# A change to a kernel

A Trainium2 kernel in Tile for eight cores. Each change is traced through the code before it is run; then its result is given, and at the end why.

## The inputs

From the reference program:

~~~python
kernel_name = 'mk_cond_resid_d2_seqx_r2_b13ec0'
~~~

The reference program's inputs, by name, type and shape, before any split over the cores:

~~~text
x: bfloat16 [8, 1024, 512]
cond_512: bfloat16 [8, 256]
L0_cond_weight: bfloat16 [512, 512]
L0_cond_bias: bfloat16 [512]
L0_cond_affine_w: bfloat16 [512, 256]
L0_cond_affine_b: bfloat16 [512]
L1_cond_k_aff_w: bfloat16 [512, 256]
L1_cond_k_aff_b: bfloat16 [512]
L1_cond_k_w: bfloat16 [512, 512]
L1_cond_k_b: bfloat16 [512]
L1_cond_o_aff_w: bfloat16 [512, 256]
L1_cond_o_aff_b: bfloat16 [512]
L1_cond_o_w: bfloat16 [512, 512]
L1_cond_o_b: bfloat16 [512]
~~~

## The kernel

This version passes the check below.

~~~python
import math
from contextlib import ExitStack
from concourse import mybir
from concourse.libnrt import PhysicalAddress, get_dma_mask_from_physical, logical_to_physical_core_id
from concourse.masks import make_identity
F32 = mybir.dt.float32
BF16 = mybir.dt.bfloat16
ACT = mybir.ActivationFunctionType
ALU = mybir.AluOpType
AX = mybir.AxisListType.X
P = 128
B, L, C, H, D = 8, 1024, 512, 16, 32
CT = C // P
CH = 256
NCH = L // CH
NB = 32
ALL = ("core_a", "core_b", "hbm")
SCALE = 1.0 / math.sqrt(D)
BIG = 30000.0
def input_shard_spec():
    return {"x": (ALL, None, None), "cond_512": (ALL, None)}
def kernel(tc, ins, outs):
    nc = tc.nc
    out = outs[0]
    x, cond = ins["x"], ins["cond_512"]
    Ws = [ins["L0_cond_weight"], ins["L1_cond_k_w"], ins["L1_cond_o_w"]]
    As = [ins["L0_cond_affine_w"], ins["L1_cond_k_aff_w"], ins["L1_cond_o_aff_w"]]
    vecs = [ins["L0_cond_affine_b"], ins["L0_cond_bias"], ins["L1_cond_k_aff_b"], ins["L1_cond_o_aff_b"]]
    k_b, o_b = ins["L1_cond_k_b"], ins["L1_cond_o_b"]
    with ExitStack() as st:
        const = st.enter_context(tc.tile_pool(name="const", bufs=1))
        work = st.enter_context(tc.tile_pool(name="work", bufs=2))
        rcv = st.enter_context(tc.tile_pool(name="rcv", bufs=1))
        psT = st.enter_context(tc.psum_pool(name="psT", bufs=2))
        psS = st.enter_context(tc.psum_pool(name="psS", bufs=2))
        psO = st.enter_context(tc.psum_pool(name="psO", bufs=1))
        oall = [const.tile([P, 4, CH], BF16, name=f"oall{n}") for n in range(NCH)]
        with tc.manual_schedule():
            body(tc, nc, const, work, psT, psS, psO, oall, x, cond, Ws, As, vecs, k_b, o_b)
        ev = [rcv.tile([P, B, 4, CH], BF16, name=f"ev{n}") for n in range(NCH)]
        pid = nc.sync.partition_id()
        with tc.collective(replica_groups=[list(range(8))], shared_outs=[e[:] for e in ev], sems=NCH) as cc:
            for arm in tc.SwitchCoreId([mybir.EngineType.Pool]):
                rank = arm.logical % 8
                first = arm.logical - rank
                phys = [logical_to_physical_core_id(first + r, arm.node_id_4, trn_type="TRN2") for r in range(8)]
                pa = PhysicalAddress.from_phys(phys[0])
                masks = [get_dma_mask_from_physical(ps, phys[0]) for ps in phys]
                total = sum(bin(m).count("1") for m in masks)
                for n in range(NCH):
                    cc.remote_dma(ev[n][:, rank], oall[n][:], remote_sem=cc.sems[n], pid=pa.pnc,
                                  routing_id=pa.rid, dma_engine_mask=masks[rank])
                if rank == 0:
                    for n in range(NCH):
                        cc.wait_inc(cc.sems[n], total, acquire=[ev[n][:]])
            with tc.If(pid == 0):
                for n in range(NCH):
                    for c in range(4):
                        for g in range(2):
                            t0 = CH * n + 64 * c
                            nc.sync.dma_start(
                                out=out[:, t0:t0 + 64, 256 * g:256 * g + 256].rearrange("b t o -> t b o"),
                                in_=ev[n][64 * g:64 * g + 64, :, c, :])
def body(tc, nc, const, work, psT, psS, psO, oall, x, cond, Ws, As, vecs, k_b, o_b):
    def tile(shape, dt, name):
        return const.tile(shape, dt, name=name)
    aff = [tile([P, CT, 256], BF16, f"aff{i}") for i in range(3)]
    Wn = [tile([P, CT, C], BF16, f"Wn{i}") for i in range(3)]
    xs = tile([P, 8, C], BF16, "xs")
    wbc = tile([P, 256], BF16, "wbc")
    vrow = tile([16, P], BF16, "vrow")
    krow = tile([16, 4, D], BF16, "krow")
    orow = tile([P, C], BF16, "orow")
    ident = tile([P, P], BF16, "ident")
    ones = tile([P, P], BF16, "ones")
    def ldw(eng, i):
        eng.dma_start(out=Wn[i][:], in_=Ws[i].rearrange("(t p) s -> p t s", p=P))
    def lda(eng, i):
        eng.dma_start(out=aff[i][:], in_=As[i].rearrange("(t p) s -> p t s", p=P))
    def ldv(eng, i):
        eng.dma_start(out=vrow[4 * i:4 * i + 4, :], in_=vecs[i].rearrange("(t p) -> t p", p=P))
    def ldx(eng, n):
        eng.dma_start(out=xs[:, 2 * n:2 * n + 2, :], in_=x[0, CH * n:CH * n + CH, :].rearrange("(t p) c -> p t c", p=P))
    mhalf = tile([P, CT], F32, "mhalf")
    nc.gpsimd.memset(mhalf[:], -0.5)
    nc.vector.memset(ones[:], 1.0)
    nc.vector.memset(orow[:], 0.0)
    make_identity(nc, ident[:])
    nc.sync.dma_start(out=wbc[:], in_=cond[0:1, :].to_broadcast([P, 256]))
    lda(nc.scalar, 0)
    ldv(nc.sync, 0)
    ldw(nc.scalar, 0)
    ldx(nc.sync, 0)
    ldv(nc.sync, 1)
    ldv(nc.sync, 2)
    ldv(nc.sync, 3)
    lda(nc.sync, 1)
    ldw(nc.sync, 1)
    ldx(nc.sync, 1)
    lda(nc.sync, 2)
    ldw(nc.sync, 2)
    ldx(nc.sync, 2)
    ldx(nc.sync, 3)
    for c in range(4):
        nc.sync.dma_start(out=krow[:, c, :], in_=k_b.rearrange("(h d) -> h d", h=H))
        nc.sync.dma_start(out=orow[32 * c:32 * c + 1, :], in_=o_b.rearrange("(a c) -> a c", a=1))
    i16 = tile([P, 16], BF16, "i16")
    blk = tile([P, 8], BF16, "blk")
    mask = tile([P, 2], F32, "mask")
    B16 = tile([P, P], BF16, "B16")
    vcol = tile([P, 16], F32, "vcol")
    kb4 = tile([P, H], F32, "kb4")
    style = tile([P, 3, CT], F32, "style")
    s2 = tile([P, 3, CT], BF16, "s2")
    demod = tile([P, 3, CT], F32, "demod")
    WT = [tile([P, CT, C], BF16, f"WT{i}") for i in range(3)]
    Wo4 = tile([P, 4, CT, C], BF16, "Wo4")
    Z3 = [tile([P, NB, 3, 16], BF16, f"Z{i}") for i in range(2)]
    V = [tile([P, NB, 33], BF16, f"V{i}") for i in range(2)]
    x1T = [tile([P, CT, CH], BF16, f"x1T{n}") for n in range(NCH)]
    gains = [1.0 / 16.0, 1.0, 1.0]
    vofs = [0, 8, 12]
    def do_style(i):
        for t in range(CT):
            junk = work.tile([P, 256], BF16, name="junk")
            nc.vector.tensor_tensor_reduce(
                out=junk[:], in0=aff[i][:, t, :], in1=wbc[:], op0=ALU.mult, op1=ALU.add,
                scale=gains[i], scalar=vcol[:, vofs[i] + t:vofs[i] + t + 1], accum_out=style[:, i, t:t + 1])
        nc.vector.tensor_mul(s2[:, i, :], style[:, i, :], style[:, i, :])
    def transposes(i):
        pt = psO.tile([P, CT, 1024], BF16, name="pO")
        for ct in range(CT):
            for ot in range(CT):
                nc.tensor.transpose(pt[:, ct, ot * P:(ot + 1) * P], Wn[i][:, ot, ct * P:(ct + 1) * P], ident[:])
        return pt
    def squares(i, pt):
        sq = work.tile([P, CT, C], BF16, name="sq")
        for ct in range(CT):
            nc.scalar.activation(sq[:, ct, :], pt[:, ct, 0:512], ACT.Square)
        return sq
    def demods(i, sq):
        pd = psS.tile([P, CT], F32, name="pS")
        for ot in range(CT):
            for ct in range(CT):
                nc.tensor.matmul(pd[:, ot:ot + 1], lhsT=sq[:, ct, ot * P:(ot + 1) * P], rhs=s2[:, i, ct:ct + 1],
                                 start=ct == 0, stop=ct == CT - 1)
        tmp = work.tile([P, CT], F32, name="tmp")
        nc.vector.tensor_scalar(out=tmp[:], in0=pd[:], scalar1=1e-8, scalar2=None, op0=ALU.add)
        nc.gpsimd.tensor_tensor(out=demod[:, i, :], in0=tmp[:], in1=mhalf[:], op=ALU.pow)
    def scaled(i):
        dg = work.tile([P, CT, P], BF16, name="dg")
        for ot in range(CT):
            nc.vector.tensor_scalar(out=dg[:, ot, :], in0=ident[:], scalar1=demod[:, i, ot:ot + 1], scalar2=None,
                                    op0=ALU.mult)
        pt = psO.tile([P, CT, 512], F32, name="pO")
        for ct in range(CT):
            for ot in range(CT):
                nc.tensor.matmul(pt[:, ct, ot * P:(ot + 1) * P], lhsT=Wn[i][:, ot, ct * P:(ct + 1) * P],
                                 rhs=dg[:, ot, :], start=True, stop=True, skip_group_check=True)
            if ct % 2:
                nc.vector.tensor_scalar(out=WT[i][:, ct, :], in0=pt[:, ct, :], scalar1=style[:, i, ct:ct + 1],
                                        scalar2=None, op0=ALU.mult)
            else:
                nc.scalar.activation(WT[i][:, ct, :], pt[:, ct, :], ACT.Copy, scale=style[:, i, ct:ct + 1])
    def xpose(n):
        xT = work.tile([P, CT, CH], BF16, name="xT")
        for j in range(2):
            pt = psT.tile([P, CT, P], BF16, name="pT")
            for ct in range(CT):
                nc.tensor.transpose(pt[:, ct, :], xs[:, 2 * n + j, ct * P:(ct + 1) * P], ident[:])
            nc.scalar.copy(out=xT[:, :, j * P:(j + 1) * P], in_=pt[:])
        return xT
    def l0(n, xT):
        for o2 in range(2):
            ps = psT.tile([P, 2, CH], F32, name="pT")
            y = work.tile([P, 2, CH], BF16, name="y")
            for k in range(2):
                ot = 2 * o2 + k
                for ct in range(CT):
                    nc.tensor.matmul(ps[:, k, :], lhsT=WT[0][:, ct, ot * P:(ot + 1) * P], rhs=xT[:, ct, :],
                                     start=ct == 0, stop=ct == CT - 1)
                nc.scalar.activation(y[:, k, :], ps[:, k, :], ACT.Identity, bias=vcol[:, 4 + ot:5 + ot],
                                     scale=demod[:, 0, ot:ot + 1])
            nc.vector.tensor_scalar(out=y[:], in0=y[:], scalar1=-256.0, scalar2=256.0, op0=ALU.max, op1=ALU.min)
            nc.vector.tensor_add(x1T[n][:, 2 * o2:2 * o2 + 2, :], y[:], xT[:, 2 * o2:2 * o2 + 2, :])
    def khalf(n, hh):
        Z = Z3[n % 2]
        kp = psT.tile([P, 8, 64], F32, name="pT")
        for h8 in range(8):
            h = 8 * hh + h8
            for ct in range(CT):
                for c in range(4):
                    nc.tensor.matmul(kp[32 * c:32 * c + 32, h8, :], lhsT=WT[1][:, ct, 32 * h:32 * h + 32],
                                     rhs=x1T[n][:, ct, 64 * c:64 * c + 64],
                                     start=ct == 0, stop=ct == CT - 1, skip_group_check=True)
        hs = slice(8 * hh, 8 * hh + 8)
        for t in range(2):
            nc.vector.tensor_tensor(out=Z[:, :, 2 * t, hs].rearrange("p b h -> p h b"),
                                    in0=kp[:].rearrange("p h (b t) -> p t h b", t=2)[:, t],
                                    in1=kb4[:, hs].unsqueeze(2).to_broadcast([P, 8, NB]), op=ALU.add)
    def scores(n):
        Z = Z3[n % 2]
        ps = psS.tile([P, NB, 16], F32, name="pS")
        for b in range(NB):
            for t in range(2):
                for c in range(4):
                    s = slice(32 * c, 32 * c + 32)
                    nc.tensor.matmul(ps[s, b, :], lhsT=Z[s, b, t:t + 2, :].rearrange("p a q -> p (a q)"),
                                     rhs=Z[s, b, 2 * t, :], start=b == 0 and t == 0, stop=False, skip_group_check=True)
        nm = work.tile([P, NB], BF16, name="nm")
        nc.vector.tensor_reduce(out=nm[:], in_=ps[:], axis=AX, op=ALU.max, negate=True)
        dm = work.tile([P, NB, 16], BF16, name="dm")
        nc.vector.tensor_tensor(out=dm[:], in0=i16[:].unsqueeze(1).to_broadcast([P, NB, 16]),
                                in1=nm[:].unsqueeze(2).to_broadcast([P, NB, 16]), op=ALU.mult)
        return ps, dm
    def softmax(n, ps, dm):
        Z, Vn = Z3[n % 2], V[n % 2]
        nc.tensor.matmul(ps[:].rearrange("p b q -> p (b q)"), lhsT=B16[:], rhs=dm[:].rearrange("p b q -> p (b q)"),
                         start=False, stop=True, skip_group_check=True)
        pbd = work.tile([P, NB, 2, 16], BF16, name="pbd")
        for t in range(2):
            nc.scalar.activation(pbd[:, :, t, :], ps[:], ACT.Exp, scale=SCALE, bias=mask[:, t:t + 1])
        nc.vector.transpose(out=Vn[:, :, 0:32], in_=Z[:, :, 0:3:2, :])
        return pbd
    def attn(n, pbd):
        Vn = V[n % 2]
        po = psO.tile([P, 4, 512], F32, name="pO")
        for b in range(NB):
            for c in range(4):
                s = slice(32 * c, 32 * c + 32)
                nc.tensor.matmul(po[s, b // 8, 33 * (b % 8):33 * (b % 8) + 33],
                                 lhsT=pbd[s, b, :, :].rearrange("p t q -> p (t q)"), rhs=Vn[s, b, :],
                                 start=True, stop=True, skip_group_check=True)
        av = po[:, :, 0:264].rearrange("p k (b d) -> p k b d", d=33)
        rd = work.tile([P, 4, 8], F32, name="rd")
        nc.vector.reciprocal(rd[:], av[:, :, :, 32])
        an = work.tile([P, 4, 8, D], BF16, name="an")
        nc.vector.tensor_tensor(out=an[:], in0=av[:, :, :, 0:32], in1=rd[:].unsqueeze(3).to_broadcast([P, 4, 8, D]),
                                op=ALU.mult)
        aT = work.tile([P, H, 64], BF16, name="aT")
        nc.vector.transpose(out=aT[:].rearrange("p h (b t) -> p b t h", t=2), in_=an[:].rearrange("p k b d -> p (k b d)"))
        return po, aT
    def oproj(n, po, aT):
        for c in range(4):
            for ft in range(CT):
                g = ft // 2
                o0 = 256 + 128 * (ft % 2)
                nc.tensor.matmul(po[64 * g:64 * g + 64, c, o0:o0 + 128],
                                 lhsT=x1T[n][:, ft, 64 * c:64 * c + 64], rhs=ident[:],
                                 start=ft % 2 == 0, stop=False, skip_group_check=True)
        for c in range(4):
            s = slice(32 * c, 32 * c + 32)
            for g in range(2):
                nc.tensor.matmul(po[64 * g:64 * g + 64, c, 256:512], lhsT=ones[s, 0:64], rhs=orow[s, 256 * g:256 * g + 256],
                                 start=False, stop=False, skip_group_check=True)
        for h in range(H):
            for c in range(4):
                s = slice(32 * c, 32 * c + 32)
                for g in range(2):
                    nc.tensor.matmul(po[64 * g:64 * g + 64, c, 256:512], lhsT=aT[s, h, :],
                                     rhs=Wo4[s, h % 4, h // 4, 256 * g:256 * g + 256],
                                     start=False, stop=h == H - 1, skip_group_check=True)
        nc.scalar.copy(out=oall[n][:], in_=po[:, :, 256:512])
    with nc.allow_low_precision("sums of one 1 and zeros"):
        nc.vector.tensor_reduce(out=i16[:], in_=ident[:].rearrange("p (a q) -> p q a", q=16), axis=AX, op=ALU.add)
        nc.vector.tensor_reduce(out=blk[:], in_=ident[:].rearrange("p (a q) -> p a q", q=16), axis=AX, op=ALU.add)
    nc.vector.tensor_reduce(out=mask[:], in_=blk[:].rearrange("p (a t) -> p t a", t=2), axis=AX, op=ALU.add)
    nc.vector.tensor_scalar(out=mask[:], in0=mask[:], scalar1=-1.0, scalar2=BIG, op0=ALU.add, op1=ALU.mult)
    nc.vector.tensor_copy(out=B16[:].rearrange("p (a q) -> p a q", q=16), in_=blk[:].unsqueeze(2).to_broadcast([P, 8, 16]))
    for i in range(2):
        nc.gpsimd.memset(Z3[i][:, :, 1, :], 0.0)
        nc.gpsimd.memset(V[i][:, :, 32:33], 1.0)
    pt0 = transposes(0)
    pv = psT.tile([P, 16], BF16, name="pT")
    nc.tensor.transpose(pv[:], vrow[:], ident[0:16, 0:16])
    nc.vector.tensor_copy(out=vcol[:], in_=pv[:])
    xT0 = xpose(0)
    do_style(0)
    for ct in range(CT):
        nc.vector.tensor_scalar(out=WT[0][:, ct, :], in0=pt0[:, ct, 0:512], scalar1=style[:, 0, ct:ct + 1],
                                scalar2=None, op0=ALU.mult)
    sq0 = squares(0, pt0)
    demods(0, sq0)
    do_style(1)
    l0(0, xT0)
    pt1 = transposes(1)
    sq1 = squares(1, pt1)
    xT1 = xpose(1)
    demods(1, sq1)
    scaled(1)
    l0(1, xT1)
    pk = psT.tile([P, H], BF16, name="pT")
    nc.tensor.transpose(pk[:], krow[:].rearrange("h c d -> h (c d)"), ident[0:16, 0:16])
    nc.vector.tensor_copy(out=kb4[:], in_=pk[:])
    khalf(0, 0)
    khalf(0, 1)
    do_style(2)
    pt2 = transposes(2)
    sq2 = squares(2, pt2)
    demods(2, sq2)
    scaled(2)
    for c in range(4):
        for r in range(4):
            nc.sync.dma_start(out=Wo4[32 * c:32 * c + 32, r], in_=WT[2][32 * r:32 * r + 32])
    prev = None
    for n in range(NCH):
        ps, dm = scores(n)
        if n + 1 < NCH:
            khalf(n + 1, 0)
        pbd = softmax(n, ps, dm)
        if prev is not None:
            oproj(n - 1, *prev)
        if n + 1 < NCH:
            khalf(n + 1, 1)
        prev = attn(n, pbd)
        if n + 2 < NCH:
            l0(n + 2, xpose(n + 2))
    oproj(NCH - 1, *prev)
~~~

## The check

Each version is built for the chip and then run in the instruction-level simulator with its race detector on. The run must end, and the outputs must be finite and agree with the reference within bounds. A version can fail by a data race, a semaphore race, a deadlock, NaN or inf, wrong values, a read of memory that it has not written, or a refusal by the build. The simulator fills memory that was never written with NaN and refuses most reads of bytes that still belong to an earlier tile. Tile gives a tile its slot at its first write; tiles of one tag take their slots in the order in which the code first writes them, while other ready work may be reordered; a deadlock over slots is found when the kernel is built.

## Change 1, to the kernel above

~~~diff
--- before.py
+++ after.py
@@ -11,9 +11,10 @@
 P = 128
 B, L, C, H, D = 8, 1024, 512, 16, 32
 CT = C // P
-CH = 256
+CH = 512
 NCH = L // CH
-NB = 32
+NS = 4
+NG = 16
 ALL = ("core_a", "core_b", "hbm")
 SCALE = 1.0 / math.sqrt(D)
 BIG = 30000.0
@@ -25,21 +26,22 @@
     x, cond = ins["x"], ins["cond_512"]
     Ws = [ins["L0_cond_weight"], ins["L1_cond_k_w"], ins["L1_cond_o_w"]]
     As = [ins["L0_cond_affine_w"], ins["L1_cond_k_aff_w"], ins["L1_cond_o_aff_w"]]
-    vecs = [ins["L0_cond_affine_b"], ins["L0_cond_bias"], ins["L1_cond_k_aff_b"], ins["L1_cond_o_aff_b"]]
-    k_b, o_b = ins["L1_cond_k_b"], ins["L1_cond_o_b"]
+    vecs = [ins["L0_cond_affine_b"], ins["L0_cond_bias"], ins["L1_cond_k_aff_b"], ins["L1_cond_k_b"],
+            ins["L1_cond_o_aff_b"]]
+    o_b = ins["L1_cond_o_b"]
     with ExitStack() as st:
         const = st.enter_context(tc.tile_pool(name="const", bufs=1))
         work = st.enter_context(tc.tile_pool(name="work", bufs=2))
         rcv = st.enter_context(tc.tile_pool(name="rcv", bufs=1))
         psT = st.enter_context(tc.psum_pool(name="psT", bufs=2))
-        psS = st.enter_context(tc.psum_pool(name="psS", bufs=2))
-        psO = st.enter_context(tc.psum_pool(name="psO", bufs=1))
-        oall = [const.tile([P, 4, CH], BF16, name=f"oall{n}") for n in range(NCH)]
+        psX = st.enter_context(tc.psum_pool(name="psX", bufs=3))
+        pieces = [(0, 0, C), (1, 0, 256), (1, 256, 512)]
+        oall = [const.tile([P, 4, o1 - o0], BF16, name=f"oall{n}_{o0}") for n, o0, o1 in pieces]
         with tc.manual_schedule():
-            body(tc, nc, const, work, psT, psS, psO, oall, x, cond, Ws, As, vecs, k_b, o_b)
-        ev = [rcv.tile([P, B, 4, CH], BF16, name=f"ev{n}") for n in range(NCH)]
+            body(tc, nc, const, work, psT, psX, oall, x, cond, Ws, As, vecs, o_b)
+        ev = [rcv.tile([P, B, 4, o1 - o0], BF16, name=f"ev{n}_{o0}") for n, o0, o1 in pieces]
         pid = nc.sync.partition_id()
-        with tc.collective(replica_groups=[list(range(8))], shared_outs=[e[:] for e in ev], sems=NCH) as cc:
+        with tc.collective(replica_groups=[list(range(8))], shared_outs=[e[:] for e in ev], sems=len(pieces)) as cc:
             for arm in tc.SwitchCoreId([mybir.EngineType.Pool]):
                 rank = arm.logical % 8
                 first = arm.logical - rank
@@ -47,29 +49,31 @@
                 pa = PhysicalAddress.from_phys(phys[0])
                 masks = [get_dma_mask_from_physical(ps, phys[0]) for ps in phys]
                 total = sum(bin(m).count("1") for m in masks)
-                for n in range(NCH):
-                    cc.remote_dma(ev[n][:, rank], oall[n][:], remote_sem=cc.sems[n], pid=pa.pnc,
+                for i, (n, o0, o1) in enumerate(pieces):
+                    cc.remote_dma(ev[i][:, rank], oall[i][:], remote_sem=cc.sems[i], pid=pa.pnc,
                                   routing_id=pa.rid, dma_engine_mask=masks[rank])
                 if rank == 0:
-                    for n in range(NCH):
-                        cc.wait_inc(cc.sems[n], total, acquire=[ev[n][:]])
+                    for i, (n, o0, o1) in enumerate(pieces):
+                        cc.wait_inc(cc.sems[i], total, acquire=[ev[i][:]])
             with tc.If(pid == 0):
-                for n in range(NCH):
-                    for c in range(4):
-                        for g in range(2):
-                            t0 = CH * n + 64 * c
-                            nc.sync.dma_start(
-                                out=out[:, t0:t0 + 64, 256 * g:256 * g + 256].rearrange("b t o -> t b o"),
-                                in_=ev[n][64 * g:64 * g + 64, :, c, :])
-def body(tc, nc, const, work, psT, psS, psO, oall, x, cond, Ws, As, vecs, k_b, o_b):
+                for i, (n, o0, o1) in enumerate(pieces):
+                    dst = out[:, CH * n:CH * n + CH, :].rearrange("b (p q) o -> p b q o", q=4)
+                    if o1 - o0 == C:
+                        for hb in range(2):
+                            bs = slice(4 * hb, 4 * hb + 4)
+                            nc.sync.dma_start(out=dst[:, bs].rearrange("p b q o -> p b (q o)"),
+                                              in_=ev[i][:, bs].rearrange("p b q o -> p b (q o)"))
+                    else:
+                        for q in range(4):
+                            nc.sync.dma_start(out=dst[:, :, q, o0:o1], in_=ev[i][:, :, q])
+def body(tc, nc, const, work, psT, psX, oall, x, cond, Ws, As, vecs, o_b):
     def tile(shape, dt, name):
         return const.tile(shape, dt, name=name)
-    aff = [tile([P, CT, 256], BF16, f"aff{i}") for i in range(3)]
-    Wn = [tile([P, CT, C], BF16, f"Wn{i}") for i in range(3)]
-    xs = tile([P, 8, C], BF16, "xs")
+    aff = [const.tile([P, CT, 256], BF16, name="aff", bufs=2) for i in range(3)]
+    Wn = [const.tile([P, CT, C], BF16, name="Wn", bufs=2) for i in range(3)]
+    xs = tile([P, 2 * NCH, 2, C], BF16, "xs")
     wbc = tile([P, 256], BF16, "wbc")
-    vrow = tile([16, P], BF16, "vrow")
-    krow = tile([16, 4, D], BF16, "krow")
+    vrow = tile([20, P], BF16, "vrow")
     orow = tile([P, C], BF16, "orow")
     ident = tile([P, P], BF16, "ident")
     ones = tile([P, P], BF16, "ones")
@@ -80,7 +84,8 @@
     def ldv(eng, i):
         eng.dma_start(out=vrow[4 * i:4 * i + 4, :], in_=vecs[i].rearrange("(t p) -> t p", p=P))
     def ldx(eng, n):
-        eng.dma_start(out=xs[:, 2 * n:2 * n + 2, :], in_=x[0, CH * n:CH * n + CH, :].rearrange("(t p) c -> p t c", p=P))
+        eng.dma_start(out=xs[:, 2 * n:2 * n + 2].rearrange("p a e c -> p a (e c)"),
+                      in_=x[0, CH * n:CH * n + CH, :].rearrange("(a p e) c -> p a (e c)", p=P, e=2))
     mhalf = tile([P, CT], F32, "mhalf")
     nc.gpsimd.memset(mhalf[:], -0.5)
     nc.vector.memset(ones[:], 1.0)
@@ -94,32 +99,30 @@
     ldv(nc.sync, 1)
     ldv(nc.sync, 2)
     ldv(nc.sync, 3)
+    ldv(nc.sync, 4)
     lda(nc.sync, 1)
     ldw(nc.sync, 1)
     ldx(nc.sync, 1)
     lda(nc.sync, 2)
     ldw(nc.sync, 2)
-    ldx(nc.sync, 2)
-    ldx(nc.sync, 3)
     for c in range(4):
-        nc.sync.dma_start(out=krow[:, c, :], in_=k_b.rearrange("(h d) -> h d", h=H))
         nc.sync.dma_start(out=orow[32 * c:32 * c + 1, :], in_=o_b.rearrange("(a c) -> a c", a=1))
     i16 = tile([P, 16], BF16, "i16")
     blk = tile([P, 8], BF16, "blk")
-    mask = tile([P, 2], F32, "mask")
+    mP = tile([P, 4], F32, "mP")
+    mL = tile([P, 4], F32, "mL")
     B16 = tile([P, P], BF16, "B16")
-    vcol = tile([P, 16], F32, "vcol")
-    kb4 = tile([P, H], F32, "kb4")
+    E32 = tile([P, D], BF16, "E32")
+    vcol = tile([P, 20], F32, "vcol")
     style = tile([P, 3, CT], F32, "style")
     s2 = tile([P, 3, CT], BF16, "s2")
     demod = tile([P, 3, CT], F32, "demod")
     WT = [tile([P, CT, C], BF16, f"WT{i}") for i in range(3)]
     Wo4 = tile([P, 4, CT, C], BF16, "Wo4")
-    Z3 = [tile([P, NB, 3, 16], BF16, f"Z{i}") for i in range(2)]
-    V = [tile([P, NB, 33], BF16, f"V{i}") for i in range(2)]
+    Zp = [tile([P, P, 48], BF16, f"Zp{i}") for i in range(NCH)]
     x1T = [tile([P, CT, CH], BF16, f"x1T{n}") for n in range(NCH)]
     gains = [1.0 / 16.0, 1.0, 1.0]
-    vofs = [0, 8, 12]
+    vofs = [0, 8, 16]
     def do_style(i):
         for t in range(CT):
             junk = work.tile([P, 256], BF16, name="junk")
@@ -128,18 +131,18 @@
                 scale=gains[i], scalar=vcol[:, vofs[i] + t:vofs[i] + t + 1], accum_out=style[:, i, t:t + 1])
         nc.vector.tensor_mul(s2[:, i, :], style[:, i, :], style[:, i, :])
     def transposes(i):
-        pt = psO.tile([P, CT, 1024], BF16, name="pO")
+        pt = psX.tile([P, CT, C], BF16, name="pX")
         for ct in range(CT):
             for ot in range(CT):
                 nc.tensor.transpose(pt[:, ct, ot * P:(ot + 1) * P], Wn[i][:, ot, ct * P:(ct + 1) * P], ident[:])
         return pt
     def squares(i, pt):
-        sq = work.tile([P, CT, C], BF16, name="sq")
+        sq = work.tile([P, CT, C], BF16, name="sq", bufs=1)
         for ct in range(CT):
-            nc.scalar.activation(sq[:, ct, :], pt[:, ct, 0:512], ACT.Square)
+            nc.scalar.activation(sq[:, ct, :], pt[:, ct, :], ACT.Square)
         return sq
     def demods(i, sq):
-        pd = psS.tile([P, CT], F32, name="pS")
+        pd = psT.tile([P, CT], F32, name="pT")
         for ot in range(CT):
             for ct in range(CT):
                 nc.tensor.matmul(pd[:, ot:ot + 1], lhsT=sq[:, ct, ot * P:(ot + 1) * P], rhs=s2[:, i, ct:ct + 1],
@@ -147,172 +150,222 @@
         tmp = work.tile([P, CT], F32, name="tmp")
         nc.vector.tensor_scalar(out=tmp[:], in0=pd[:], scalar1=1e-8, scalar2=None, op0=ALU.add)
         nc.gpsimd.tensor_tensor(out=demod[:, i, :], in0=tmp[:], in1=mhalf[:], op=ALU.pow)
+    def styled(i, pt):
+        for ct in range(CT):
+            nc.vector.tensor_scalar(out=WT[i][:, ct, :], in0=pt[:, ct, :], scalar1=style[:, i, ct:ct + 1],
+                                    scalar2=None, op0=ALU.mult)
     def scaled(i):
-        dg = work.tile([P, CT, P], BF16, name="dg")
+        dg = work.tile([P, CT, P], BF16, name="dg", bufs=1)
         for ot in range(CT):
             nc.vector.tensor_scalar(out=dg[:, ot, :], in0=ident[:], scalar1=demod[:, i, ot:ot + 1], scalar2=None,
                                     op0=ALU.mult)
-        pt = psO.tile([P, CT, 512], F32, name="pO")
         for ct in range(CT):
+            pt = psT.tile([P, 512], F32, name="pT")
             for ot in range(CT):
-                nc.tensor.matmul(pt[:, ct, ot * P:(ot + 1) * P], lhsT=Wn[i][:, ot, ct * P:(ct + 1) * P],
+                nc.tensor.matmul(pt[:, ot * P:(ot + 1) * P], lhsT=Wn[i][:, ot, ct * P:(ct + 1) * P],
                                  rhs=dg[:, ot, :], start=True, stop=True, skip_group_check=True)
             if ct % 2:
-                nc.vector.tensor_scalar(out=WT[i][:, ct, :], in0=pt[:, ct, :], scalar1=style[:, i, ct:ct + 1],
+                nc.vector.tensor_scalar(out=WT[i][:, ct, :], in0=pt[:], scalar1=style[:, i, ct:ct + 1],
                                         scalar2=None, op0=ALU.mult)
             else:
-                nc.scalar.activation(WT[i][:, ct, :], pt[:, ct, :], ACT.Copy, scale=style[:, i, ct:ct + 1])
+                nc.scalar.activation(WT[i][:, ct, :], pt[:], ACT.Copy, scale=style[:, i, ct:ct + 1])
     def xpose(n):
         xT = work.tile([P, CT, CH], BF16, name="xT")
-        for j in range(2):
+        for c in range(4):
+            cc, ch = c // 2, c % 2
             pt = psT.tile([P, CT, P], BF16, name="pT")
             for ct in range(CT):
-                nc.tensor.transpose(pt[:, ct, :], xs[:, 2 * n + j, ct * P:(ct + 1) * P], ident[:])
-            nc.scalar.copy(out=xT[:, :, j * P:(j + 1) * P], in_=pt[:])
+                nc.tensor.transpose(pt[:, ct, :], xs[:, 2 * n + ch, cc, ct * P:(ct + 1) * P], ident[:])
+            nc.scalar.copy(out=xT[:, :, c * P:(c + 1) * P], in_=pt[:])
         return xT
-    def l0(n, xT):
-        for o2 in range(2):
-            ps = psT.tile([P, 2, CH], F32, name="pT")
-            y = work.tile([P, 2, CH], BF16, name="y")
-            for k in range(2):
-                ot = 2 * o2 + k
-                for ct in range(CT):
-                    nc.tensor.matmul(ps[:, k, :], lhsT=WT[0][:, ct, ot * P:(ot + 1) * P], rhs=xT[:, ct, :],
-                                     start=ct == 0, stop=ct == CT - 1)
-                nc.scalar.activation(y[:, k, :], ps[:, k, :], ACT.Identity, bias=vcol[:, 4 + ot:5 + ot],
-                                     scale=demod[:, 0, ot:ot + 1])
+    def l0(n, xT, ots):
+        for ot in ots:
+            ps = psT.tile([P, CH], F32, name="pT")
+            y = work.tile([P, CH], BF16, name="y")
+            for ct in range(CT):
+                nc.tensor.matmul(ps[:], lhsT=WT[0][:, ct, ot * P:(ot + 1) * P], rhs=xT[:, ct, :],
+                                 start=ct == 0, stop=ct == CT - 1)
+            nc.scalar.activation(y[:], ps[:], ACT.Identity, bias=vcol[:, 4 + ot:5 + ot], scale=demod[:, 0, ot:ot + 1])
             nc.vector.tensor_scalar(out=y[:], in0=y[:], scalar1=-256.0, scalar2=256.0, op0=ALU.max, op1=ALU.min)
-            nc.vector.tensor_add(x1T[n][:, 2 * o2:2 * o2 + 2, :], y[:], xT[:, 2 * o2:2 * o2 + 2, :])
-    def khalf(n, hh):
-        Z = Z3[n % 2]
-        kp = psT.tile([P, 8, 64], F32, name="pT")
-        for h8 in range(8):
-            h = 8 * hh + h8
+            nc.vector.tensor_add(x1T[n][:, ot, :], y[:], xT[:, ot, :])
+    kTs = {}
+    def kproj(n, ots):
+        if n not in kTs:
+            kTs[n] = work.tile([P, CT, CH], BF16, name="kT", bufs=1)
+        kT = kTs[n]
+        for ot in ots:
+            ps = psT.tile([P, CH], F32, name="pT")
             for ct in range(CT):
-                for c in range(4):
-                    nc.tensor.matmul(kp[32 * c:32 * c + 32, h8, :], lhsT=WT[1][:, ct, 32 * h:32 * h + 32],
-                                     rhs=x1T[n][:, ct, 64 * c:64 * c + 64],
-                                     start=ct == 0, stop=ct == CT - 1, skip_group_check=True)
-        hs = slice(8 * hh, 8 * hh + 8)
-        for t in range(2):
-            nc.vector.tensor_tensor(out=Z[:, :, 2 * t, hs].rearrange("p b h -> p h b"),
-                                    in0=kp[:].rearrange("p h (b t) -> p t h b", t=2)[:, t],
-                                    in1=kb4[:, hs].unsqueeze(2).to_broadcast([P, 8, NB]), op=ALU.add)
-    def scores(n):
-        Z = Z3[n % 2]
-        ps = psS.tile([P, NB, 16], F32, name="pS")
-        for b in range(NB):
-            for t in range(2):
-                for c in range(4):
-                    s = slice(32 * c, 32 * c + 32)
-                    nc.tensor.matmul(ps[s, b, :], lhsT=Z[s, b, t:t + 2, :].rearrange("p a q -> p (a q)"),
-                                     rhs=Z[s, b, 2 * t, :], start=b == 0 and t == 0, stop=False, skip_group_check=True)
-        nm = work.tile([P, NB], BF16, name="nm")
-        nc.vector.tensor_reduce(out=nm[:], in_=ps[:], axis=AX, op=ALU.max, negate=True)
-        dm = work.tile([P, NB, 16], BF16, name="dm")
-        nc.vector.tensor_tensor(out=dm[:], in0=i16[:].unsqueeze(1).to_broadcast([P, NB, 16]),
-                                in1=nm[:].unsqueeze(2).to_broadcast([P, NB, 16]), op=ALU.mult)
-        return ps, dm
-    def softmax(n, ps, dm):
-        Z, Vn = Z3[n % 2], V[n % 2]
-        nc.tensor.matmul(ps[:].rearrange("p b q -> p (b q)"), lhsT=B16[:], rhs=dm[:].rearrange("p b q -> p (b q)"),
-                         start=False, stop=True, skip_group_check=True)
-        pbd = work.tile([P, NB, 2, 16], BF16, name="pbd")
-        for t in range(2):
-            nc.scalar.activation(pbd[:, :, t, :], ps[:], ACT.Exp, scale=SCALE, bias=mask[:, t:t + 1])
-        nc.vector.transpose(out=Vn[:, :, 0:32], in_=Z[:, :, 0:3:2, :])
-        return pbd
-    def attn(n, pbd):
-        Vn = V[n % 2]
-        po = psO.tile([P, 4, 512], F32, name="pO")
-        for b in range(NB):
+                nc.tensor.matmul(ps[:], lhsT=WT[1][:, ct, ot * P:(ot + 1) * P], rhs=x1T[n][:, ct, :],
+                                 start=ct == 0, stop=ct == CT - 1)
+            nc.scalar.activation(kT[:, ot, :], ps[:], ACT.Identity, bias=vcol[:, 12 + ot:13 + ot],
+                                 scale=demod[:, 1, ot:ot + 1])
+    Lt = {}
+    def select(n, rs):
+        kT = kTs[n]
+        for r in rs:
+            sr = slice(32 * r, 32 * r + 32)
+            ps = psT.tile([P, CT, P], F32, name="pT")
             for c in range(4):
-                s = slice(32 * c, 32 * c + 32)
-                nc.tensor.matmul(po[s, b // 8, 33 * (b % 8):33 * (b % 8) + 33],
-                                 lhsT=pbd[s, b, :, :].rearrange("p t q -> p (t q)"), rhs=Vn[s, b, :],
+                nc.tensor.matmul(ps[32 * c:32 * c + 32], lhsT=ident[sr, sr],
+                                 rhs=kT[sr, :, P * c:P * c + P], start=True, stop=True, skip_group_check=True)
+            zo = Zp[n][:, :, r:16:4].rearrange("p t i -> p i t")
+            if r % 2:
+                nc.vector.tensor_copy(out=zo, in_=ps[:])
+            else:
+                nc.scalar.copy(out=zo, in_=ps[:])
+    def expand(n, s):
+        Lt[n, s] = work.tile([P, 32, 4, 16], BF16, name="L", bufs=2)
+        ts = slice(32 * s, 32 * s + 32)
+        for c in range(4):
+            nc.vector.tensor_scalar(out=Lt[n, s][:, :, c, :], in0=Zp[n][:, ts, 0:16], scalar1=mL[:, c:c + 1], scalar2=None,
+                                    op0=ALU.mult)
+    def scores(n, s):
+        px = psX.tile([P, 2, 512], F32, name="pX")
+        for g in range(NG):
+            for e in range(2):
+                t = 32 * s + 2 * g + e
+                nc.tensor.matmul(px[64 * e:64 * e + 64, g // 8, 48 * (g % 8):48 * (g % 8) + 48],
+                                 lhsT=Lt[n, s][:, t - 32 * s].rearrange("p c j -> p (c j)"), rhs=Zp[n][:, t, :],
+                                 start=g % 8 == 0, stop=False, skip_group_check=True)
+        sv = px[:, :, 0:384].rearrange("p k (g w) -> p k g w", w=48)
+        nm = work.tile([P, 2, 8], BF16, name="nm", bufs=3)
+        nc.vector.tensor_reduce(out=nm[:], in_=sv[:, :, :, 0:16], axis=AX, op=ALU.max, negate=True)
+        dm = work.tile([P, NG, 16], BF16, name="dm", bufs=3)
+        nc.vector.tensor_tensor(out=dm[:], in0=i16[:].unsqueeze(1).to_broadcast([P, NG, 16]),
+                                in1=nm[:].rearrange("p k g -> p (k g)").unsqueeze(2).to_broadcast([P, NG, 16]),
+                                op=ALU.mult)
+        Vn = V[(NS * n + s) % 3]
+        nc.scalar.copy(out=Vn[:, :, 0:32].rearrange("p (k g) d -> p k g d", k=2), in_=sv[:, :, :, 16:48])
+        return px, sv, dm, Vn
+    V = [tile([P, NG, 33], BF16, f"V{i}") for i in range(3)]
+    def softmax(px, sv, dm, Vn):
+        for k in range(2):
+            nc.tensor.matmul(sv[:, k, :, 0:16], lhsT=B16[:], rhs=dm[:, 8 * k:8 * k + 8, :], start=False, stop=True,
+                             skip_group_check=True)
+        pe = work.tile([P, 2, 8, 16], BF16, name="pe", bufs=3)
+        nc.scalar.activation(pe[:], sv[:, :, :, 0:16], ACT.Exp, scale=SCALE)
+        pbd = work.tile([P, NG, 4, 16], BF16, name="pbd", bufs=3)
+        for c in range(4):
+            nc.vector.tensor_scalar(out=pbd[:, :, c, :], in0=pe[:].rearrange("p k g q -> p (k g) q"),
+                                    scalar1=mP[:, c:c + 1], scalar2=None, op0=ALU.mult)
+        return px, pbd, Vn
+    aTs = {}
+    def attn(n, s, px, pbd, Vn):
+        if s == 0:
+            aTs[n] = work.tile([P, H, P], BF16, name="aT")
+        for g in range(NG):
+            for e in range(2):
+                es = slice(64 * e, 64 * e + 64)
+                nc.tensor.matmul(px[es, g // 8, 33 * (g % 8):33 * (g % 8) + 33],
+                                 lhsT=pbd[es, g].rearrange("p c q -> p (c q)"), rhs=Vn[es, g, :],
                                  start=True, stop=True, skip_group_check=True)
-        av = po[:, :, 0:264].rearrange("p k (b d) -> p k b d", d=33)
-        rd = work.tile([P, 4, 8], F32, name="rd")
+        av = px[:, :, 0:264].rearrange("p k (g d) -> p k g d", d=33)
+        rd = work.tile([P, 2, 8], F32, name="rd")
         nc.vector.reciprocal(rd[:], av[:, :, :, 32])
-        an = work.tile([P, 4, 8, D], BF16, name="an")
-        nc.vector.tensor_tensor(out=an[:], in0=av[:, :, :, 0:32], in1=rd[:].unsqueeze(3).to_broadcast([P, 4, 8, D]),
+        an = work.tile([P, 2, 8, D], BF16, name="an")
+        nc.vector.tensor_tensor(out=an[:], in0=av[:, :, :, 0:32], in1=rd[:].unsqueeze(3).to_broadcast([P, 2, 8, D]),
                                 op=ALU.mult)
-        aT = work.tile([P, H, 64], BF16, name="aT")
-        nc.vector.transpose(out=aT[:].rearrange("p h (b t) -> p b t h", t=2), in_=an[:].rearrange("p k b d -> p (k b d)"))
-        return po, aT
-    def oproj(n, po, aT):
-        for c in range(4):
-            for ft in range(CT):
-                g = ft // 2
-                o0 = 256 + 128 * (ft % 2)
-                nc.tensor.matmul(po[64 * g:64 * g + 64, c, o0:o0 + 128],
-                                 lhsT=x1T[n][:, ft, 64 * c:64 * c + 64], rhs=ident[:],
-                                 start=ft % 2 == 0, stop=False, skip_group_check=True)
-        for c in range(4):
-            s = slice(32 * c, 32 * c + 32)
-            for g in range(2):
-                nc.tensor.matmul(po[64 * g:64 * g + 64, c, 256:512], lhsT=ones[s, 0:64], rhs=orow[s, 256 * g:256 * g + 256],
-                                 start=False, stop=False, skip_group_check=True)
-        for h in range(H):
-            for c in range(4):
-                s = slice(32 * c, 32 * c + 32)
-                for g in range(2):
-                    nc.tensor.matmul(po[64 * g:64 * g + 64, c, 256:512], lhsT=aT[s, h, :],
-                                     rhs=Wo4[s, h % 4, h // 4, 256 * g:256 * g + 256],
-                                     start=False, stop=h == H - 1, skip_group_check=True)
-        nc.scalar.copy(out=oall[n][:], in_=po[:, :, 256:512])
+        nc.vector.transpose(out=aTs[n][:].rearrange("p h (e u) -> p u e h", e=2)[:, 16 * s:16 * s + 16],
+                            in_=an[:].rearrange("p k g d -> p (k g d)"))
+    def ostart(n, o0, o1):
+        w = o1 - o0
+        pq = psX.tile([P, 2, 512], F32, name="pX")
+        pt = [psT.tile([P, 512], F32, name="pT") for _ in range(2)]
+        po = [pq[:, 0, 0:w], pq[:, 1, 0:w], pt[0][:, 0:w], pt[1][:, 0:w]]
+        xv = x1T[n][:].rearrange("p f (a e u g) -> p f a g e u", a=2, e=2, g=2)
+        for Q in range(4):
+            g, cc = Q // 2, Q % 2
+            for i, ft in enumerate(range(o0 // P, o1 // P)):
+                nc.tensor.matmul(po[Q][:, i * P:(i + 1) * P], lhsT=xv[:, ft, cc, g], rhs=ident[:],
+                                 start=i == 0, stop=False, skip_group_check=True)
+        for Q in range(4):
+            s = slice(32 * Q, 32 * Q + 32)
+            nc.tensor.matmul(po[Q], lhsT=ones[s, :], rhs=orow[s, o0:o1], start=False, stop=False, skip_group_check=True)
+        return po
+    def oheads(n, po, o0, o1, hs):
+        for h in hs:
+            for Q in range(4):
+                s = slice(32 * Q, 32 * Q + 32)
+                nc.tensor.matmul(po[Q], lhsT=aTs[n][s, h, :], rhs=Wo4[s, h % 4, h // 4, o0:o1],
+                                 start=False, stop=h == H - 1, skip_group_check=True)
+    def oend(i, po):
+        for Q in range(4):
+            if Q % 2:
+                nc.vector.tensor_copy(out=oall[i][:, Q], in_=po[Q])
+            else:
+                nc.scalar.copy(out=oall[i][:, Q], in_=po[Q])
     with nc.allow_low_precision("sums of one 1 and zeros"):
         nc.vector.tensor_reduce(out=i16[:], in_=ident[:].rearrange("p (a q) -> p q a", q=16), axis=AX, op=ALU.add)
         nc.vector.tensor_reduce(out=blk[:], in_=ident[:].rearrange("p (a q) -> p a q", q=16), axis=AX, op=ALU.add)
-    nc.vector.tensor_reduce(out=mask[:], in_=blk[:].rearrange("p (a t) -> p t a", t=2), axis=AX, op=ALU.add)
-    nc.vector.tensor_scalar(out=mask[:], in0=mask[:], scalar1=-1.0, scalar2=BIG, op0=ALU.add, op1=ALU.mult)
+        nc.vector.tensor_reduce(out=E32[:], in_=ident[:].rearrange("p (a q) -> p q a", q=D), axis=AX, op=ALU.add)
+    nc.vector.tensor_reduce(out=mP[:], in_=blk[:].rearrange("p (a t) -> p t a", t=4), axis=AX, op=ALU.add)
+    nc.vector.tensor_reduce(out=mL[:], in_=blk[:].rearrange("p (a t) -> p a t", t=2), axis=AX, op=ALU.add)
     nc.vector.tensor_copy(out=B16[:].rearrange("p (a q) -> p a q", q=16), in_=blk[:].unsqueeze(2).to_broadcast([P, 8, 16]))
-    for i in range(2):
-        nc.gpsimd.memset(Z3[i][:, :, 1, :], 0.0)
+    for i in range(3):
         nc.gpsimd.memset(V[i][:, :, 32:33], 1.0)
+    for n in range(NCH):
+        nc.gpsimd.tensor_copy(out=Zp[n][:, :, 16:48], in_=E32[:].unsqueeze(1).to_broadcast([P, P, D]))
     pt0 = transposes(0)
-    pv = psT.tile([P, 16], BF16, name="pT")
-    nc.tensor.transpose(pv[:], vrow[:], ident[0:16, 0:16])
+    pv = psT.tile([P, 20], BF16, name="pT")
+    nc.tensor.transpose(pv[:], vrow[:], ident[0:20, 0:20])
     nc.vector.tensor_copy(out=vcol[:], in_=pv[:])
-    xT0 = xpose(0)
+    xTA = xpose(0)
     do_style(0)
-    for ct in range(CT):
-        nc.vector.tensor_scalar(out=WT[0][:, ct, :], in0=pt0[:, ct, 0:512], scalar1=style[:, 0, ct:ct + 1],
-                                scalar2=None, op0=ALU.mult)
+    styled(0, pt0)
     sq0 = squares(0, pt0)
     demods(0, sq0)
+    pt1 = transposes(1)
     do_style(1)
-    l0(0, xT0)
-    pt1 = transposes(1)
+    l0(0, xTA, range(4))
+    styled(1, pt1)
     sq1 = squares(1, pt1)
-    xT1 = xpose(1)
     demods(1, sq1)
-    scaled(1)
-    l0(1, xT1)
-    pk = psT.tile([P, H], BF16, name="pT")
-    nc.tensor.transpose(pk[:], krow[:].rearrange("h c d -> h (c d)"), ident[0:16, 0:16])
-    nc.vector.tensor_copy(out=kb4[:], in_=pk[:])
-    khalf(0, 0)
-    khalf(0, 1)
+    xTB = xpose(1)
+    kproj(0, range(4))
+    l0(1, xTB, range(2))
+    select(0, range(4))
+    expand(0, 0)
+    expand(0, 1)
     do_style(2)
     pt2 = transposes(2)
-    sq2 = squares(2, pt2)
-    demods(2, sq2)
-    scaled(2)
-    for c in range(4):
-        for r in range(4):
-            nc.sync.dma_start(out=Wo4[32 * c:32 * c + 32, r], in_=WT[2][32 * r:32 * r + 32])
-    prev = None
-    for n in range(NCH):
-        ps, dm = scores(n)
-        if n + 1 < NCH:
-            khalf(n + 1, 0)
-        pbd = softmax(n, ps, dm)
-        if prev is not None:
-            oproj(n - 1, *prev)
-        if n + 1 < NCH:
-            khalf(n + 1, 1)
-        prev = attn(n, pbd)
-        if n + 2 < NCH:
-            l0(n + 2, xpose(n + 2))
-    oproj(NCH - 1, *prev)
+    ex = [(n, s) for n in range(NCH) for s in range(NS)]
+    sc, sm = {}, {}
+    po = None
+    for i in range(len(ex) + 1):
+        if i == 4:
+            select(1, range(4))
+            expand(1, 0)
+            expand(1, 1)
+        if i < len(ex):
+            sc[i] = scores(*ex[i])
+        if i in (0, 1):
+            expand(0, i + 2)
+        if i in (4, 5):
+            expand(1, i - 2)
+        if i == 0:
+            sq2 = squares(2, pt2)
+            demods(2, sq2)
+        if i == 1:
+            scaled(2)
+            for c in range(4):
+                for r in range(4):
+                    nc.sync.dma_start(out=Wo4[32 * c:32 * c + 32, r], in_=WT[2][32 * r:32 * r + 32])
+        if i == 2:
+            l0(1, xTB, range(2, 4))
+        if i == 3:
+            kproj(1, range(4))
+        if i >= 1:
+            attn(*ex[i - 1], *sm.pop(i - 1))
+        if i == 5:
+            po = ostart(0, 0, C)
+        if 5 <= i <= 8:
+            oheads(0, po, 0, C, range(4 * (i - 5), 4 * (i - 5) + 4))
+        if i == 8:
+            oend(0, po)
+        if i < len(ex):
+            sm[i] = softmax(*sc.pop(i))
+    for o0 in (0, 256):
+        po = ostart(1, o0, o0 + 256)
+        oheads(1, po, o0, o0 + 256, range(H))
+        oend(1 + o0 // 256, po)
~~~

### Trace

1. The hunks in order.
 - Constants: `CH` 512, `NCH` 2, `NS` 4, `NG` 16.
 - `vecs` gains `k_b` as its fourth entry.
 - Pools: `psX` (3 slots) replaces `psS` and `psO`. `oall`/`ev` become three pieces with three semaphores.
 - Output DMAs use token `4p+q`.
 - `aff` and `Wn` take `bufs=2` for three tiles each; `xs` becomes [P,4,2,C]; `vrow` has 20 rows.
 - New `mP`, `mL`, `E32`, `Zp`, `L`, `kT`. `styled`, `kproj`, `select`, `expand` and `scores` replace the per-head projections.
 - `attn`, `ostart`, `oheads` and `oend` are rewritten, and so is the driver loop.

2. PSUM. A `pX` tile is 4 KiB in every use ([P,4,512] bf16 or [P,2,512] fp32): 3 × 2 banks. `pT` tiles are at most 2 KiB: 2 banks. That makes exactly 8.

3. SBUF in bytes.
 - const: oall 8192, aff 4096, Wn 8192, xs 8192, wbc 512, vrow 256, orow 1024, ident and ones 512, small columns with B16 and E32 616, WT 12288, Wo4 16384, Zp 24576, x1T 8192, V 3168. Total 96200.
 - work: junk 1024, sq 4096, tmp 32, dg 1024, xT 8192, y 2048, kT 4096, L 8192, nm 96, dm 1536, pe 1536, pbd 6144, aT 8192, rd 128, an 2048. Total 48384.
 - rcv: 32768 + 2 × 16384 = 65536.
 - The sum is 210120, and 32-byte padding adds under 200. The Trainium skill's SBUF page gives 224 KiB less 16 KiB of descriptor scratch, about 208 KiB. It fits with about 2.7 KB over.

4. Do `aff` and `Wn` deadlock? `lda(nc.sync, 2)` is the third first write of its tag and comes before `do_style(0)` in the text. It needs `aff[0]` free. `do_style(0)` needs `aff[0]`, `wbc` and `vcol`. `wbc` and all five `ldv` loads sit ahead of `lda(2)` on the sync queue, while `aff[0]` and `Wn[0]` come on the scalar queue. Behind `lda(2)` are only `ldw(2)`, the `orow` loads and the Wo4 copies. `ldw(2)` needs `Wn[0]`, read only by `transposes(0)`. No cycle exists between queues. A strictly global emission order under `manual_schedule` would be another matter; the printed lines do not show one.

5. `pX` slots through the loop.
 - First writes: pt0, pt1, pt2, px0 to px5, pq, px6, px7, then two more pq.
 - px0 follows `squares(0)`, and px1 follows `squares(1)`. px2 at i=2 needs pt2, read last by `squares(2, pt2)` at i=0.
 - px3 needs px0, finished by `attn` at i=1.
 - At i=5 px5 is live, `attn(4)` has run, then pq takes a slot. At i=6 the live tiles are pq, px5 and px6, three. At i=7 px5 is gone.
 - The final pieces start after `oend(0)`. Every wait is met by earlier work.

6. `pT` slots. `ostart(0)` holds both from i=5 until `oend` at i=8. Do other users fall between? `scaled` is at 1, `l0` at 2, `kproj` at 3, `select(1)` at 4. None falls later, so the slots suffice.

7. Other rotating tags. L(0,2) reuses L(0,0) after `scores` at i=0; L(1,0) at i=4 reuses L(0,2), read at i=2; L(1,1) reuses L(0,3), read at i=3. The single `kT` is rewritten at i=3, after `select(0)`. `sq` and `dg` are serial. `xTB` is the second of two `xT` tiles. V rotates over three, and `attn(i-1)` uses a different one from `scores(i)`.

8. Token order. `xs` holds token 256a+2p+e, and `xpose` reads `a=c%2`, `e=c//2`, so column 128c+t is token 256(c%2)+2t+c//2. In `attn`, t=32s+2g+e. The 32×32 transpose of partition 64e+16c+q puts data at partition 32Q+d with Q=2e+c//2, and free index m=64(c%2)+16s+g. Then 4m+Q = 256(c%2)+4u+2e+c//2, the same token with t=2u+e. `xv` takes a=Q%2, g=Q//2, in agreement. `dst` uses `(p q)`, q=4. All match.

9. Score algebra. `select` puts head `r+4*i` of chunk c at partitions 32c+d. `mL[p,a]` is p//32==a, so block c of L gives the 16×16 scores of chunk c alone. `E32` is 1 at p%32==d, so columns 16:48 return V. `mP[p,t]` is (p//16)%4==t, matching output row 64e+16c+j. The negated row maximum is placed through `B16` on columns; the score matrix is symmetric, so it is the column maximum too.

10. Written bits. In `scores`, `start=g % 8 == 0` clears each bank for partitions 0-63, then 64-127, before any other group there; later groups find clear bits and overwrite. The `softmax` matmul with `start=False` adds to columns 0:16. The PSUM page of the Trainium skill makes that clearing per bank × quadrant, so the halves do not harm each other. `attn` uses `start=True` on columns already read into `Vn` and `pe`. In `ostart` only i==0 starts; the next blocks overwrite, and the heads accumulate.

11. Row tiles. `oheads` gives each Q its own bank: two of pq, two of pT. `attn` has two row tiles in one bank, but on quadrants 0-1 and 2-3; the collision measured in that same PSUM page needs a shared quadrant. `select` keeps one row tile per `pT` tile.

12. Sources. `vcol` 12:16 is `k_b` and 16:20 the output affine bias, matching `vofs` and `bias=vcol[:, 12 + ot:13 + ot]`. `WT[1]` now holds style only, and `kproj` applies `demod[:, 1]`. `Zp` columns 16:48 come from the GpSimd copy, which touches only SBUF. `x1T[1]` is whole after i=2, before `kproj(1)`. `aTs[0]` is whole after i=4, before `oheads` at i=5.

13. Operand forms. `lhsT=xv[:, ft, cc, g]` has two free dims (2 × 64), unlike the flattened weights elsewhere. The count is 128, matching the output; 64 steps of 2 reach exactly the step of 128. `sv[:, k, :, 0:16]` is a strided output inside one bank.

14. Collective. Pieces, `shared_outs`, semaphores, sends and waits all run over the same three-entry list; `total` is per piece. Each `oall[i]` is filled by four `oend` copies of matching width.

15. No fault follows from these steps. The riskiest access is the third `aff`/`Wn` load, closed by the ordering on `nc.sync` in which all inputs of `do_style(0)` precede it; next is the SBUF margin of under 3 KiB. The forecast is a pass, with a build refusal or slot deadlock as the residue.

Verdict before the run: it passes the check (chance of passing: 74 in 100).

### Result

The version passed the check.

## Why change 1 passed

A near version deadlocked:

~~~text
concourse.bass_interp.DeadlockException: Deadlock detected!
Tile pX_1199 (needed by I-1200, InstMatmult from kernel.py::228) is waiting for a slot of tag 'pX' (without tag= or offset=, a tile's tag is its name) of pool 'psX' (bufs=3); all of that tag's slots are held by pX_1070, pX_1160, pX_981.
If the tiles on a line above must be live at the same time, raise bufs= for their tag or give some of them another tag.
Core 0, ins I-1201, InstMatmult from kernel.py::228 deadlocked waiting for instruction I-1200, InstMatmult from kernel.py::228 to start in instruction I-1201
[cut]
~~~

From that version to this one:

~~~diff
--- before.py
+++ after.py
@@ -236,5 +236,5 @@
                                 in1=nm[:].rearrange("p k g -> p (k g)").unsqueeze(2).to_broadcast([P, NG, 16]),
                                 op=ALU.mult)
-        Vn = V[s % 3]
+        Vn = V[(NS * n + s) % 3]
         nc.scalar.copy(out=Vn[:, :, 0:32].rearrange("p (k g) d -> p k g d", k=2), in_=sv[:, :, :, 16:48])
         return px, sv, dm, Vn
@@ -333,5 +333,15 @@
     sc, sm = {}, {}
     po = None
-    for i in range(len(ex) + 2):
+    for i in range(len(ex) + 1):
+        if i == 4:
+            select(1, range(4))
+            expand(1, 0)
+            expand(1, 1)
+        if i < len(ex):
+            sc[i] = scores(*ex[i])
+        if i in (0, 1):
+            expand(0, i + 2)
+        if i in (4, 5):
+            expand(1, i - 2)
         if i == 0:
             sq2 = squares(2, pt2)
@@ -346,24 +356,14 @@
         if i == 3:
             kproj(1, range(4))
-        if i == 4:
-            select(1, range(4))
-            expand(1, 0)
-            expand(1, 1)
+        if i >= 1:
+            attn(*ex[i - 1], *sm.pop(i - 1))
+        if i == 5:
+            po = ostart(0, 0, C)
+        if 5 <= i <= 8:
+            oheads(0, po, 0, C, range(4 * (i - 5), 4 * (i - 5) + 4))
+        if i == 8:
+            oend(0, po)
         if i < len(ex):
-            sc[i] = scores(*ex[i])
-        if i in (0, 1):
-            expand(0, i + 2)
-        if i in (5, 6):
-            expand(1, i - 3)
-        if 1 <= i <= len(ex):
-            sm[i - 1] = softmax(*sc.pop(i - 1))
-        if i >= 2:
-            attn(*ex[i - 2], *sm.pop(i - 2))
-        if i == 6:
-            po = ostart(0, 0, C)
-        if 6 <= i <= 9:
-            oheads(0, po, 0, C, range(4 * (i - 6), 4 * (i - 6) + 4))
-        if i == 9:
-            oend(0, po)
+            sm[i] = softmax(*sc.pop(i))
     for o0 in (0, 256):
         po = ostart(1, o0, o0 + 256)
~~~

The tightest place is the `pX` tag with three slots. `pq` from `po = ostart(0, 0, C)` keeps one until `oend(0, po)` at i=8, so the scores have two slots meanwhile. `attn(*ex[i - 1], *sm.pop(i - 1))` keeps only px5 open when `pq` is taken. px6 gets the third slot. `attn` ends px5 at i=6, and px7 reuses that slot at i=7.

The near version ran `attn(*ex[i - 2], *sm.pop(i - 2))`, so three score tiles overlapped. At i=6 `attn` ended px4 and `pq` took its place beside px5 and px6. At i=7 the text put `scores(7)` ahead of `attn(5)`, the last reader of px5. On the tensor queue the px7 matmuls waited for a slot that could only be freed once the `attn(5)` matmuls behind them had run and the vector engine had read their result.

The message fits. It names a matmul that needs the tile pX_1199 while pX_1070, pX_1160 and pX_981 hold all three slots; these are px7 against px6, `pq` and px5. The hunk header puts the `in1=nm[:]` line at 236, so line 228 is the matmul in `scores`. Counting one number for each tile and each instruction of the near version, px6 comes 89 after px5, `pq` 90 after px6 and px7 39 after `pq`, which gives 981, 1070, 1160 and 1199. The changed `V` index is apart from this deadlock: with `V[s % 3]`, `scores(4)` would have overwritten the `V[0]` that `attn(3)` had still to read. The rule, given in the check above, is that a tile gets its slot at its first write; here that write waits for a free slot of its tag.

The trace in hindsight. The forecast was right. Step 5 decided it. It counted `pq`, px5 and px6 at i=6, with px5 gone at i=7, and a recount agrees. Step 3's 210120 bytes and step 2's eight banks also recount exactly.

No step's conclusion proved false, but two steps overstate. Step 4 says that only `ldw(2)`, the `orow` loads and the Wo4 copies are behind `lda(2)`; the output DMAs are on `nc.sync` too, at the end. Step 15 has all inputs of `do_style(0)` ahead on `nc.sync`, while `aff[0]` comes on the scalar queue, as step 4 says. Step 15 ranked the third `aff`/`Wn` load as the riskiest access, but the near version's run shows that the turnover of step 5 was the tight place.

The pass settles step 4's doubt about a global emission order and the SBUF margin in step 15. It settles nothing about the chip.

To carry over. When a software-pipelined loop shares a PSUM tag with a tile held over several trips, count the live tiles at each first write in text order. Under `manual_schedule`, check that the last readers of the tile whose slot is needed, and the matmuls that those readers wait for, come earlier in the text than the first write that needs the slot.
